# A change to a kernel

A Trainium2 kernel in raw Bass. Each change is traced through the code before it is run; then its result is given, and at the end why.

## The inputs

From the reference program:

~~~python
kernel_name = 'mk_seq_postln_d2_jaxref_r8_6ba805'
~~~

The reference program's inputs, by name, type and shape:

~~~text
L0_attn_inputs: float32 [16, 256, 128]
L0_attn_ln1_g: float32 [128]
L0_attn_ln1_b: float32 [128]
L0_attn_ln2_g: float32 [128]
L0_attn_ln2_b: float32 [128]
L0_attn_tm_mix_k: float32 [128]
L0_attn_tm_mix_v: float32 [128]
L0_attn_tm_mix_r: float32 [128]
L0_attn_tm_Wk: float32 [128, 128]
L0_attn_tm_Wv: float32 [128, 128]
L0_attn_tm_Wr: float32 [128, 128]
L0_attn_time_decay: float32 [128]
L0_attn_time_first: float32 [128]
L0_attn_Wo: float32 [128, 128]
L0_attn_cm_mix_k: float32 [128]
L0_attn_cm_mix_r: float32 [128]
L0_attn_cm_Wk: float32 [128, 512]
L0_attn_cm_Wv: float32 [512, 128]
L0_attn_cm_Wr: float32 [128, 128]
L0_ffn_router_w: float32 [128, 8]
L0_ffn_router_b: float32 [8]
L0_ffn_w1: float32 [8, 128, 1024]
L0_ffn_b1: float32 [8, 1024]
L0_ffn_w2: float32 [8, 512, 128]
L0_ffn_b2: float32 [8, 128]
L1_attn_W_qkv: float32 [128, 384]
L1_attn_qn_w: float32 [128]
L1_attn_kn_w: float32 [128]
L1_attn_W_out: float32 [128, 128]
L1_attn_b_out: float32 [128]
L1_ffn_gamma_x: float32 [128]
L1_ffn_gamma_slot: float32 [128]
L1_ffn_slot_embeds: float32 [8, 64, 128]
L1_ffn_w1: float32 [128, 512]
L1_ffn_w2: float32 [512, 128]
~~~

## The kernel

This version passes the check below. Parts that the changes do not touch are left out, as marked.

~~~python
from contextlib import ExitStack
import concourse.bass as bass
from concourse import mybir
ALU = mybir.AluOpType
ACT = mybir.ActivationFunctionType
F32 = mybir.dt.float32
BF16 = mybir.dt.bfloat16
I32 = mybir.dt.int32
AX = mybir.AxisListType.X
P = 128
U = 2
C_IDENT, C_UPPER, C_BLOCK, C_HEADS = 0, 128, 256, 384
# ... lines 13 to 15 left out
class Chain:
    def __init__(self, eng, sem, turn=0, per_turn=0):
        self.eng, self.sem, self.turn, self.per_turn, self.n = eng, sem, turn, per_turn, 0
# ... lines 19 to 22 left out
    def wait(self, n=None):
        n = self.n if n is None else n
        self.eng.wait_ge(self.sem, self.turn * self.per_turn + n if self.per_turn else n)
    def close(self):
        assert self.n == self.per_turn, f"per_turn should be {self.n}"
def settle(eng, sem, value, passed):
    eng.wait_ge(sem, value)
    eng.sem_inc(passed, 1)
def two_layer_kernel(nc, x_in, vecs_in, rows_in, consts_in, w, out):
    SEQ, T, D = x_in.shape
    NT = T // P
# ... lines 34 to 37 left out
    E, _, GLU = w["w1"].shape
# ... lines 39 to 43 left out
    SLOTS = w["slots"].shape[0]
# ... lines 45 to 52 left out
    with ctx:
# ... lines 54 to 57 left out
        def sem(name, scope=ctx):
            made = scope.enter_context(nc.semaphore(name))
            if scope is rwkv_sems:
                used_semaphores.append(made)
            if scope is expert_sems:
                expert_semaphores.append(made)
            return made
        def pair(name, scope=ctx):
            return [sem(f"{name}{u}", scope) for u in range(U)]
        def sb(name, shape, dt=F32, scope=ctx):
            return scope.enter_context(nc.sbuf_tensor(name, shape, dt))
        banks = ctx.enter_context(nc.psum_tensor("banks", [P, 8, 512], F32))
        def bank(u, k, lo=0, hi=512):
# ... lines 71 to 95 left out
        pool_passed = sem("pool_passed")
# ... lines 97 to 121 left out
        with nc.Block() as block:
# ... lines 123 to 158 left out
            def _(dve):
# ... lines 160 to 164 left out
                c.step(dve.tensor_tensor(U_PLUS_W, NEG_W, vec(V_FIRST), ALU.add))
# ... lines 166 to 180 left out
        def bufs(name, shape, dt=F32, scope=rw):
            return [sb(f"{name}{u}", shape, dt, scope) for u in range(U)]
# ... lines 183 to 240 left out
        def stats(dve, c, i, src, u):
            for j in range(NT):
                c.step(dve.bn_stats(moments[u][:, j, :], src[j]))
            settle(dve, c.sem, i * c.per_turn + c.n, vec_passed)
            for j in range(NT):
                dve.bn_aggr(mean_var[u][:, j, :], moments[u][:, j, :]).then_inc(var_ready[u], 1)
        with nc.Block() as block:
# ... lines 248 to 255 left out
            def _(pe):
                def turn(u, src, done):
                    for j in range(NT):
                        last = pe.transpose(bank(u, 0, j * P, (j + 1) * P), src[:, j, :], ident)
                    last.then_inc(done[u], 1)
# ... lines 261 to 264 left out
                with pe.Fori(0, TURNS) as i:
                    for u in range(U):
                        pe.wait_ge(normed_ready[u], i * 4 + 2)
                        turn(u, normed[u], turned)
# ... lines 269 to 279 left out
                    for u in range(U):
                        pe.wait_ge(normed_ready[u], i * 4 + 4)
                        turn(u, normed[u], turned)
# ... lines 283 to 303 left out
                    for u in range(U):
                        pe.wait_ge(xa_ready[u], i * 2 + 2)
                        turn(u, normed[u], xa_turned)
# ... lines 307 to 315 left out
            def _(act):
                with act.Fori(0, TURNS) as i:
# ... lines 318 to 343 left out
                    for u in range(U):
                        act.wait_ge(xa_turned[u], i + 1)
                        act.activation(xa_cols[u][:, :], bank(u, 0, 0, T), ACT.Copy).then_inc(xa_cols_ready[u], 1)
            @block.gpsimd
            def _(pool):
# ... lines 349 to 352 left out
                with pool.Fori(0, TURNS) as i:
                    c = Chain(pool, pool_rwkv, i, 6)
                    def rstds(u, k, e):
                        pool.wait_ge(var_ready[u], i * 6 + 2 * k)
                        c.step(pool.tensor_tensor(rstd[u][:, :], mean_var[u][:, :, 1], eps[:, e, :], ALU.add))
# ... lines 358 to 362 left out
                    for u in range(U):
                        rstds(u, 2, EPS_TM)
                        pool.wait_ge(x1_ready[u], i + 1)
                        pool.tensor_tensor(x01[u][:, :, :], x0[u][:, :, :], x1[u][:, :, :], ALU.add
# ... lines 367 to 377 left out
            def _(dve):
                dve.wait_ge(borders_set, 3 * U)
                dve.wait_ge(rows_in_sem, 32)
                for u in range(U):
                    dve.sem_inc(x_free[u], 1)
                    dve.sem_inc(logits_saved[u], 1)
                with dve.Fori(0, TURNS) as i:
# ... lines 385 to 396 left out
                    for u in range(U):
# ... lines 398 to 400 left out
                        c.step(dve.tensor_tensor_scan(peak[u][:, 1:T + 1], NEG_W.to_broadcast([P, T]), key,
                                                      -1e38, ALU.add, ALU.max))
                        c.wait()
                        k = c.step(dve.scalar_tensor_tensor(delta[u][:, :], key, vec(V_FIRST), before,
                                                            ALU.add, ALU.subtract))
# ... lines 406 to 411 left out
                    for u in range(U):
# ... lines 413 to 415 left out
                        bb = c.step(dve.tensor_tensor_scan(state[u][:, 1, 1:T + 1], keep[u][:, 1, :],
                                                           take[u][:, 1, :], 0.0, ALU.mult, ALU.add))
                        c.wait(k)
                        aa = c.step(dve.tensor_tensor_scan(state[u][:, 0, 1:T + 1], keep[u][:, 1, :],
                                                           taken[u][:, :], 0.0, ALU.mult, ALU.add))
# ... lines 421 to 428 left out
                        den = c.step(dve.tensor_tensor(frac[u][:, 1, :], frac[u][:, 1, :],
                                                       take[u][:, 0, :], ALU.add))
                        c.wait(num)
                        num = c.step(dve.tensor_tensor(frac[u][:, 0, :], frac[u][:, 0, :],
                                                       value[u][:, :], ALU.add))
# ... lines 434 to 437 left out
                        num = c.step(dve.scalar_tensor_tensor(frac[u][:, 0, :], r_tanh[u][:, :], 1.0,
                                                              frac[u][:, 0, :], ALU.add, ALU.mult))
# ... lines 440 to 442 left out
                    for u in range(U):
                        dve.wait_ge(wo_ready[u], i + 1)
                        dve.tensor_tensor(x1[u][:, :, :], x0[u][:, :, :],
                                          bank(u, 3, 0, T).rearrange("p (j d) -> p j d", d=D),
                                          ALU.add).then_inc(x1_ready[u], 1)
# ... lines 448 to 452 left out
                    for u in range(U):
                        dve.wait_ge(rc_done[u], i + 1)
                        dve.wait_ge(cv_ready[u], i + 1)
                        c.step(dve.scalar_tensor_tensor(
                            gated[u][:, :, :], rc_tanh[u][:, :, :], 1.0,
                            bank(u, 3, 0, T).rearrange("p (j d) -> p j d", d=D), ALU.add, ALU.mult))
                        dve.wait_ge(x01_ready[u], i + 1)
                        c.wait()
                        c.step(dve.scalar_tensor_tensor(gated[u][:, :, :], gated[u][:, :, :], 0.5,
                                                        x01[u][:, :, :], ALU.mult, ALU.add))
# ... lines 463 to 470 left out
                    for u in range(U):
                        dve.wait_ge(logits_ready[u], i + 1)
                        dve.tensor_tensor(logits[:, bass.ds((i * U + u) * NT, NT), :],
                                          bank(u, 0, T, T + NT * E).rearrange("p (j e) -> p j e", e=E),
                                          router_b[:, :].unsqueeze(1).to_broadcast([P, NT, E]),
                                          ALU.add).then_inc(logits_saved[u], 1)
# ... lines 477 to 505 left out
        with nc.Block() as block:
            @block.vector
            def _(dve):
# ... lines 509 to 513 left out
                then(dve.tensor_reduce(best[:, :], logits[:, :, :], AX, ALU.max))
# ... lines 515 to 518 left out
                then(dve.tensor_reduce(best[:, :], candidate[:, :, :], AX, ALU.max))
# ... lines 520 to 524 left out
                then(dve.tensor_tensor_scan(so_far[:, :, :].rearrange("p e t -> p (e t)"), restart,
                                            in_tile[:, :, :].rearrange("p e t -> p (e t)"),
                                            0.0, ALU.mult, ALU.add))
# ... lines 528 to 530 left out
                then(dve.tensor_reduce(tiles_of[:, :], more_than[:, :, :], AX, ALU.add))
                then(dve.tensor_tensor_scan(tiles_end[:, :], restart[:, 1:1 + E], tiles_of[:, :],
                                            0.0, ALU.mult, ALU.add))
# ... lines 534 to 536 left out
                then(dve.tensor_tensor(place[:, :, :], rank, so_far[:, :, :].rearrange("p e t -> p t e"), ALU.add))
                then(dve.tensor_tensor(place[:, :, :], place[:, :, :],
                                       first_row[:, :].unsqueeze(1).to_broadcast(wide), ALU.add))
                then(dve.tensor_tensor(place[:, :, :], place[:, :, :], chosen[:, :, :], ALU.mult))
                then(dve.tensor_reduce(place_sum[:, :], place[:, :, :], AX, ALU.add))
# ... lines 542 to 544 left out
                then(dve.tensor_reduce(expert_f[:, :], ended[:, :, :], AX, ALU.add))
# ... lines 546 to 563 left out
        def bufs(name, shape, dt=F32, scope=ex):
            return [sb(f"{name}{u}", shape, dt, scope) for u in range(U)]
# ... lines 566 to 582 left out
        with nc.Block() as block:
# ... lines 584 to 596 left out
            def _(pe):
# ... lines 598 to 600 left out
                for u in range(U):
                    pe.sem_inc(xg_turned[u], 1)
# ... lines 603 to 633 left out
            def _(act):
                with act.Fori(0, XTILES // U) as i:
                    for u in range(U):
                        act.wait_ge(xg_turned[u], i + 2)
                        act.activation(xg_cols[u][:, :], bank(u, 0, 0, P), ACT.Copy).then_inc(xg_cols_ready[u], 1)
# ... lines 639 to 641 left out
                    for u in range(U):
                        act.wait_ge(hidden_turned[u], i + 1)
                        act.activation(hidden_cols[u][:, :, :].rearrange("p c t -> p (c t)"), bank(u, 3), ACT.Copy
# ... lines 645 to 650 left out
            def _(dve):
                for u in range(U):
                    dve.sem_inc(y_rows_ready[u], 1)
                    dve.sem_inc(y_stored[u], 16)
# ... lines 655 to 670 left out
                    pool.sem_clear(used)
            @block.vector
            def _(dve):
                for used in expert_semaphores[1::2]:
                    dve.sem_clear(used)
        expert_sems.close()
        l1 = ExitStack()
        def bufs(name, shape, dt=F32, scope=l1):
            return [sb(f"{name}{u}", shape, dt, scope) for u in range(U)]
        w_qkv = sb("w_qkv", [P, 3 * D], scope=l1)
        w_out = sb("w_out", [P, D], scope=l1)
        ffn_w1 = sb("ffn_w1", [P, HID], scope=l1)
        ffn_w2 = sb("ffn_w2", [P, HC, D], scope=l1)
        slot_rows = sb("slot_rows", [P, SC, D], scope=l1)
        slot_sq = sb("slot_sq", [P, SC, 2], scope=l1)
        slot_cols = sb("slot_cols", [P, SLOTS], scope=l1)
        square_junk = sb("square_junk", [P, D], scope=l1)
        y_idx = bufs("y_idx", [P, NT], I32)
        y_got = bufs("y_got", [P, NT, D])
        summed = bufs("summed", [P, NT, D])
        moments = bufs("moments_a", [P, NT, 6])
        mean_var = bufs("mean_var_a", [P, NT, 2])
        rstd = bufs("rstd_a", [P, NT])
        summed_e = bufs("summed_e", [P, NT, D])
# ... lines 695 to 700 stand in the diff
        mean_var_b = bufs("mean_var_b", [P, NT, 2])
        rstd_b = bufs("rstd_b", [P, NT])
        xb = bufs("xb", [P, NT, D])
        xb_bias = bufs("xb_bias", [P, NT, D])
        cols = bufs("cols", [P, T])
        junk = bufs("junk", [P, D])
        qk_sq = bufs("qk_sq", [P, 2 * NT])
        qk_rms = bufs("qk_rms", [P, 2 * NT])
        q_rows = bufs("q_rows", [P, NT, D])
        q_cols = bufs("q_cols", [P, T])
        k_rows = bufs("k_rows", [P, NT, D])
        v_rows = bufs("v_rows", [P, NT, N129])
        kv_heads = bufs("kv_heads", [P, D + HEADS])
        norm_inv = bufs("norm_inv", [P, NT, HEADS])
        att = bufs("att", [P, NT, D])
        att_cols = bufs("att_cols", [P, T])
        xc = bufs("xc", [P, NT, D])
        xc_sq = bufs("xc_sq", [P, NT])
        xc_rms = bufs("xc_rms", [P, NT])
        xn = bufs("xn", [P, NT, N129])
        xn_cols = bufs("xn_cols", [P, T])
        slot_peak = bufs("slot_peak", [P, SC], BF16)
        token_peak = bufs("token_peak", [P, NT], BF16)
        slot_shift = bufs("slot_shift", [SC, SC, P], BF16)
        token_shift = bufs("token_shift", [NT, NT, P], BF16)
        dispatch = bufs("dispatch", [P, NT, SLOTS])
        combine = bufs("combine", [P, SC, T])
        slot_inv = bufs("slot_inv", [P, SC])
        slots_n = bufs("slots_n", [P, SC, D])
        slots_cols = bufs("slots_cols", [P, SLOTS])
        act_cols = bufs("act_cols", [P, HC, SLOTS])
        processed = bufs("processed", [P, SC, N129])
        out_inv = bufs("out_inv", [P, NT])
        final = bufs("final", [P, NT, D])
        ident_bf = sb("ident_bf", [P, P], BF16, scope=l1)
        slot_sq_ready = sem("slot_sq_ready", l1)
        slot_rms_ready = sem("slot_rms_ready", l1)
        slot_rows_ready = sem("slot_rows_ready", l1)
        slot_turned = sem("slot_turned", l1)
        slot_cols_ready = sem("slot_cols_ready", l1)
        ones_set = sem("ones_set", l1)
        mix_read = sem("mix_read", l1)
        vec_slots = sem("vec_slots", l1)
        pool_slots = sem("pool_slots", l1)
# ... lines 745 to 751 stand in the diff
            xn_cols_ready by_slot_ready slot_peak_ready slot_peak_turned slot_shift_ready
            by_token_ready token_peak_ready by_token_shifted dispatch_ready token_peak_turned
            token_shift_ready by_slot_shifted combine_ready slots_ready slots_n_ready slots_turned
            slots_cols_ready hid_ready gelu_ready proc_ready processed_ready mix_ready
            final_ready final_stored""".split()
        S = {n: pair(n, l1) for n in names}
        STEPS_LOOPED = 2 * ((SEQ - 4) // 2)
        last_looped = STEPS_LOOPED
        def pipeline(eng, step):
            def place(turn, k):
                return k % 2, turn + k // 2
            for s in range(-3, 1):
                step(lambda k, s=s: place(0, s + k), live(s))
            with eng.Fori(0, STEPS_LOOPED // 2) as i:
                for s in (1, 2):
                    step(lambda k, s=s: place(i, s + k), "GEAFB")
            for s in range(last_looped + 1, SEQ + 1):
                step(lambda k, s=s: place(0, s + k), live(s))
        def live(s):
            return "".join(part for part, k in (("G", 3), ("E", 2), ("A", 1), ("F", 0), ("B", -1)) if 0 <= s + k < SEQ)
        def tile_of(u, n):
            return bass.ds((n * 2 + u) * NT, NT)
        LT, L = banks[:, 2:4, :], banks[:, 4:6, :]
        def by_slot(s):
# ... lines 776 to 778 left out
        with nc.Block() as block:
            @block.sync
            def _(sp):
                sp.dma_start(w_qkv[:, :], w["W_qkv"]).then_inc(layer1_w_sem, 16)
                sp.dma_start(w_out[:, :], w["W_out"]).then_inc(layer1_w_sem, 16)
# ... lines 784 to 786 left out
                def step(at, parts):
                    if "B" in parts:
                        u, n = at(-1)
                        sp.wait_ge(S["final_ready"][u], n * NT + NT)
                        sp.dma_start(out_rows[bass.ds(n * 2 + u, 1)].squeeze(0), final[u][:, :, :]
                                     ).then_inc(S["final_stored"][u], 16)
                pipeline(sp, step)
                for u in range(U):
                    sp.wait_ge(S["final_stored"][u], 16 + 16 * TURNS)
            @block.tensor
            def _(pe):
                def turn(dst, src, u, done):
                    for j in range(NT):
                        last = pe.transpose(dst[:, j * P:(j + 1) * P], src[u][:, j, 0:D], ident)
                    last.then_inc(S[done][u], 1)
                def step(at, parts):
                    a, f, b = "A" in parts, "F" in parts, "B" in parts
                    ua, na = at(1)
                    uf, nf = at(0)
                    ub, nb = at(-1)
                    def hidden_chunks(chunks):
                        for c in chunks:
                            if c >= 2:
                                pe.wait_ge(S["gelu_ready"][ub], nb * HC + c - 1)
                            pe.matmul(banks[:, 6 + c % 2, :], ffn_w1[:, c * P:(c + 1) * P], slots_cols[ub][:, :],
                                      start=True, stop=True).then_inc(S["hid_ready"][ub], 1)
                    def process(slots):
                        for s in slots:
                            for c in range(HC):
                                last = pe.matmul(banks[:, 6, s * D:(s + 1) * D], act_cols[ub][:, c, s * P:(s + 1) * P],
# ... lines 817 to 824 stand in the diff
                        hidden_chunks((0, 1))
# ... lines 826 to 837 stand in the diff
                            last = pe.matmul(by_slot(s), slot_cols[:, s * P:(s + 1) * P], xn_cols[uf][:, :],
                                             start=(s % 2 == 0), stop=False, skip_group_check=True)
                        last.then_inc(S["by_slot_ready"][uf], 1)
                    if b:
                        hidden_chunks((2, 3))
                    if f:
                        pe.wait_ge(S["slot_peak_ready"][uf], nf + 1)
                        pe.transpose(peak_turned[0:SC, :], slot_peak[uf][:, :], ident_bf[:, :]
                                     ).then_inc(S["slot_peak_turned"][uf], 1)
                    if a:
                        pe.wait_ge(S["q_rows_ready"][ua], na * NT + NT)
                        pe.wait_ge(S["k_rows_ready"][ua], na + 1)
                        pe.wait_ge(S["v_rows_ready"][ua], na + 1)
                        turn(banks[:, 0, :], q_rows, ua, "q_turned")
                        for j in range(NT):
                            last = pe.matmul(banks[:, 1, 0:N129], k_rows[ua][:, j, :], v_rows[ua][:, j, :],
                                             start=(j == 0), stop=(j == NT - 1))
                        last.then_inc(S["kv_sum_ready"][ua], 1)
                    if f:
                        pe.wait_ge(S["slot_shift_ready"][uf], nf + 1)
                        for j in range(NT):
                            last = pe.matmul(banks[:, 4 + j, :], xn_cols[uf][:, j * P:(j + 1) * P], slot_cols[:, :],
                                             start=True, stop=False, skip_group_check=True)
                        last.then_inc(S["by_token_ready"][uf], 1)
                    if b:
                        pe.wait_ge(S["gelu_ready"][ub], nb * HC + HC)
                        process((0, 1))
                    if f:
                        pe.wait_ge(S["token_peak_ready"][uf], nf + 1)
# ... lines 867 to 871 left out
                    if a:
                        pe.wait_ge(S["q_cols_ready"][ua], na + 1)
                        pe.wait_ge(S["kv_heads_ready"][ua], na * 2 + 2)
                        for j in range(NT):
                            last = pe.matmul(banks[:, 1, j * (D + HEADS):(j + 1) * (D + HEADS)],
                                             q_cols[ua][:, j * P:(j + 1) * P], kv_heads[ua][:, :],
                                             start=True, stop=True)
                        last.then_inc(S["att_ready"][ua], 1)
                    if b:
                        process((2, 3)).then_inc(S["proc_ready"][ub], 1)
                    if f:
                        pe.wait_ge(S["dispatch_ready"][uf], nf * NT + NT)
                        pe.transpose(token_turned[0:NT, :], token_peak[uf][:, :], ident_bf[:, :]
                                     ).then_inc(S["token_peak_turned"][uf], 1)
                    if a:
                        pe.wait_ge(S["att_rows_ready"][ua], na + 1)
                        turn(banks[:, 0, :], att, ua, "att_turned")
                    if b:
                        pe.wait_ge(S["processed_ready"][ub], nb + 1)
                        for j in range(NT):
                            for s in range(SC):
                                last = pe.matmul(banks[:, 7, j * N129:(j + 1) * N129],
                                                 combine[ub][:, s, j * P:(j + 1) * P], processed[ub][:, s, :],
                                                 start=(s == 0), stop=(s == SC - 1))
                        last.then_inc(S["mix_ready"][ub], 1)
                    if f:
                        pe.wait_ge(S["token_shift_ready"][uf], nf + 1)
                        shift = token_shift[uf][:, :, :].rearrange("c j p -> c (j p)")
                        for s in range(SC):
# ... lines 901 to 913 stand in the diff
                            for j in range(NT):
# ... lines 915 to 920 stand in the diff
                        for s in range(SC):
                            last = pe.transpose(banks[:, 2, s * P:(s + 1) * P], slots_n[uf][:, s, :], ident)
                        last.then_inc(S["slots_turned"][uf], 1)
                pe.wait_ge(slot_rows_ready, SC)
                for s in range(SC):
                    last = pe.transpose(banks[:, 0, s * P:(s + 1) * P], slot_rows[:, s, :], ident)
                last.then_inc(slot_turned, 1)
                pe.wait_ge(slot_cols_ready, 1)
                pe.wait_ge(layer1_w_sem, 16 * 5)
                pipeline(pe, step)
            @block.scalar
            def _(act):
                act.wait_ge(layer1_w_sem, 16 * 5)
                for s in range(SC):
                    act.activation(square_junk[:, :], slot_rows[:, s, :], ACT.Square,
                                   accum_out=slot_sq[:, s, 0:1]).then_inc(slot_sq_ready, 1)
                    act.wait_ge(slot_sq_ready, s + 1)
                act.wait_ge(slot_turned, 1)
                act.activation(slot_cols[:, :], banks[:, 0, :], ACT.Copy).then_inc(slot_cols_ready, 1)
                def step(at, parts):
                    a, f, b = "A" in parts, "F" in parts, "B" in parts
                    ua, na = at(1)
                    uf, nf = at(0)
                    ub, nb = at(-1)
                    def gelus(chunks):
                        for c in chunks:
# ... lines 947 to 955 stand in the diff
                        act.wait_ge(S["xn_turned"][uf], nf + 1)
                        act.activation(xn_cols[uf][:, :], banks[:, 4, 0:T], ACT.Copy).then_inc(S["xn_cols_ready"][uf], 1)
                    if a:
# ... lines 959 to 970 stand in the diff
                        act.wait_ge(S["q_turned"][ua], na + 1)
                        act.activation(q_cols[ua][:, :], banks[:, 0, 0:T], ACT.Relu, scale=vec(V_QN)
                                       ).then_inc(S["q_cols_ready"][ua], 1)
                    if f:
                        act.wait_ge(S["by_token_shifted"][uf], nf + 1)
                        for j in range(NT):
                            act.activation(dispatch[uf][:, j, :], banks[:, 4 + j, :], ACT.Exp
                                           ).then_inc(S["dispatch_ready"][uf], 1)
                    if a:
                        act.wait_ge(S["att_turned"][ua], na + 1)
                        act.activation(att_cols[ua][:, :], banks[:, 0, 0:T], ACT.Copy).then_inc(S["att_cols_ready"][ua], 1)
                    if f:
# ... lines 983 to 998 stand in the diff
                for u in range(U):
                    pool.memset(v_rows[u][:, :, D:D + 1], 1.0).then_inc(ones_set, 1)
                    pool.memset(xn[u][:, :, D:D + 1], 1.0).then_inc(ones_set, 1)
                    pool.memset(processed[u][:, :, D:D + 1], 1.0).then_inc(ones_set, 1)
                c = Chain(pool, pool_slots)
                pool.wait_ge(slot_sq_ready, SC)
                c.step(pool.tensor_scalar(slot_sq[:, :, 1], slot_sq[:, :, 0], 1e-24, 1.0 / D, ALU.max, ALU.mult))
                c.wait()
                pool.tensor_tensor(slot_sq[:, :, 0], slot_sq[:, :, 1], neg_half[:, 0:SC], ALU.pow
                                   ).then_inc(slot_rms_ready, 1)
                def gather(u, n):
                    settle(pool, S["idx_ready"][u], n + 1, pool_passed)
                    for j in range(NT):
                        pool.indirect_dma_start(y_got[u][:, j, :], None, sorted_y,
                                                bass.IndirectOffsetOnAxis(ap=y_idx[u][:, j:j + 1], axis=0)
                                                ).then_inc(S["y_gathered"][u], 16)
                def step(at, parts):
                    a, b = "A" in parts, "B" in parts
                    ua, na = at(1)
                    def to_rstd(u, var_sem, value, mv, dst, done, c):
                        pool.wait_ge(var_sem, value)
                        c.step(pool.tensor_tensor(dst[u][:, :], mv[u][:, :, 1], eps[:, EPS_LN, :], ALU.add))
                        c.wait()
                        pool.tensor_tensor(dst[u][:, :], dst[u][:, :], neg_half[:, 0:NT], ALU.pow).then_inc(done, 1)
                    if "G" in parts:
                        gather(*at(3))
                    if "F" in parts:
                        u, n = at(0)
                        pool.wait_ge(S["xc_ready"][u], n * NT + NT)
                        pool.wait_ge(S["mix_added"][u], n + 1)
                        pool.tensor_tensor(x_kept[u][:, :, :], xc[u][:, :, :], zeros[:, :].unsqueeze(1).to_broadcast([P, NT, D]),
                                           ALU.add).then_inc(S["kept"][u], 1)
                    if a:
                        c = Chain(pool, pool_a[ua], na, 3)
                        pool.wait_ge(S["xb_ready"][ua], na * NT + NT)
# ... lines 1034 to 1040 stand in the diff
                        pool.tensor_tensor(qk_rms[ua][:, :], qk_rms[ua][:, :], neg_half[:, 0:2 * NT], ALU.pow
                                           ).then_inc(S["qk_rms_ready"][ua], 1)
                    if "E" in parts:
                        u, n = at(2)
                        to_rstd(u, S["var_e"][u], n * NT + NT, mean_var_e, rstd_e, S["rstd_e"][u],
                                Chain(pool, pool_e[u], n, 1))
                    if a:
                        to_rstd(ua, S["var_a"][ua], na * NT + NT, mean_var, rstd, S["rstd_a"][ua], c)
                        settle(pool, S["xc_sq_ready"][ua], na * NT + NT, pool_passed)
                        c.step(pool.tensor_scalar(xc_rms[ua][:, :], xc_sq[ua][:, :], 1e-24, 1.0 / D,
                                                  ALU.max, ALU.mult))
                        c.wait()
                        pool.tensor_tensor(xc_rms[ua][:, :], xc_rms[ua][:, :], neg_half[:, 0:NT], ALU.pow
                                           ).then_inc(S["xc_rms_ready"][ua], 1)
                        c.close()
                    if b:
                        u, n = at(-1)
                        to_rstd(u, S["var_b"][u], n * NT + NT, mean_var_b, rstd_b, S["rstd_b"][u],
                                Chain(pool, pool_b[u], n, 1))
                for u in range(U):
                    pool.wait_ge(y_stored[u], 16 + 16 * (XTILES // U))
                pipeline(pool, step)
            @block.vector
            def _(dve):
                p = Chain(dve, vec_slots)
                p.step(dve.tensor_copy(ident_bf[:, :], ident))
                dve.wait_ge(slot_rms_ready, 1)
                for s in range(SC):
                    dve.scalar_tensor_tensor(slot_rows[:, s, :], slot_rows[:, s, :], slot_sq[:, s, 0:1],
                                             rows[:, R_GS, :], ALU.mult, ALU.mult).then_inc(slot_rows_ready, 1)
                dve.wait_ge(ones_set, 3 * U)
                p.wait()
                dve.sem_inc(mix_read, 1)
                for u in range(U):
                    dve.sem_inc(S["final_stored"][u], 16)
                    dve.sem_inc(S["mix_added"][u], 1)
                def stats_of(c, src, moments, mean_var, done):
                    for j in range(NT):
                        c.step(dve.bn_stats(moments[:, j, :], src[:, j, :]))
                    settle(dve, c.sem, c.turn * c.per_turn + c.n, vec_passed)
                    for j in range(NT):
                        dve.bn_aggr(mean_var[:, j, :], moments[:, j, :]).then_inc(done, 1)
                def normalised(dst, src, mean_var, rstd, done):
                    for j in range(NT):
                        dve.tensor_scalar(dst[:, j, :], src[:, j, :], mean_var[:, j, 0:1],
                                          rstd[:, j:j + 1], ALU.subtract, ALU.mult).then_inc(done, 1)
                def indices(u, n):
                    dve.tensor_copy(y_idx[u][:, :], slot_of[:, tile_of(u, n)]).then_inc(S["idx_ready"][u], 1)
                def step(at, parts):
                    a, f, b = "A" in parts, "F" in parts, "B" in parts
                    ua, na = at(1)
                    uf, nf = at(0)
                    ub, nb = at(-1)
                    ca = Chain(dve, vec_a[ua], na, 7)
                    cf = Chain(dve, vec_f[uf], nf, 1)
                    cb = Chain(dve, vec_b[ub], nb, 5)
                    e = "E" in parts
                    ue, ne = at(2)
# ... lines 1099 to 1104 stand in the diff
                                          AX, ALU.max, negate=True).then_inc(S["slot_peak_ready"][uf], 1)
                        dve.wait_ge(S["slot_peak_turned"][uf], nf + 1)
                        dve.tensor_tensor(slot_shift[uf][:, :, :],
                                          consts[0:SC, C_DIAG:C_DIAG + SC].unsqueeze(2).to_broadcast([SC, SC, P]),
                                          peak_turned[0:SC, :].unsqueeze(1).to_broadcast([SC, SC, P]),
                                          ALU.mult).then_inc(S["slot_shift_ready"][uf], 1)
                    if a:
                        dve.wait_ge(S["qk_rms_ready"][ua], na + 1)
                        for j in range(NT):
                            dve.tensor_scalar(q_rows[ua][:, j, :], banks[:, j, 0:D], qk_rms[ua][:, j:j + 1],
                                              None, ALU.mult).then_inc(S["q_rows_ready"][ua], 1)
                        for j in range(NT):
                            ca.step(dve.scalar_tensor_tensor(k_rows[ua][:, j, :], banks[:, j, D:2 * D],
                                                             qk_rms[ua][:, NT + j:NT + j + 1], rows[:, R_KN, :],
                                                             ALU.mult, ALU.mult))
                        ca.wait()
                        dve.tensor_scalar(k_rows[ua][:, :, :], k_rows[ua][:, :, :], 0.0, None, ALU.max
                                          ).then_inc(S["k_rows_ready"][ua], 1)
                    if e:
                        dve.wait_ge(S["y_gathered"][ue], ne * 16 * NT + 16 * NT)
                        ce.step(dve.tensor_tensor(summed_e[ue][:, :, :], xa[:, tile_of(ue, ne), :],
                                                  y_got[ue][:, :, :], ALU.add))
                        ce.wait()
                        stats_of(ce, summed_e[ue], moments_e[ue], mean_var_e[ue], S["var_e"][ue])
                        ce.close()
                    if f:
                        dve.wait_ge(S["by_token_ready"][uf], nf + 1)
                        dve.tensor_reduce(token_peak[uf][:, :], L, AX, ALU.max, negate=True
                                          ).then_inc(S["token_peak_ready"][uf], 1)
                    if a:
                        dve.wait_ge(S["kv_sum_ready"][ua], na + 1)
# ... lines 1136 to 1140 left out
                        dve.wait_ge(S["att_ready"][ua], na + 1)
                        ca.step(dve.tensor_scalar(norm_inv[ua][:, :, :], o[:, :, D:D + HEADS], 1e-6, None, ALU.add))
# ... lines 1143 to 1153 left out
                    if e:
                        dve.wait_ge(S["rstd_e"][ue], ne + 1)
                        normalised(xb[ue], summed_e[ue], mean_var_e[ue], rstd_e[ue], S["xb_ready"][ue])
                    if f:
                        dve.wait_ge(S["token_peak_turned"][uf], nf + 1)
                        dve.tensor_tensor(token_shift[uf][:, :, :],
                                          consts[0:NT, C_DIAG:C_DIAG + NT].unsqueeze(2).to_broadcast([NT, NT, P]),
                                          token_turned[0:NT, :].unsqueeze(1).to_broadcast([NT, NT, P]),
                                          ALU.mult).then_inc(S["token_shift_ready"][uf], 1)
                    if b:
                        o = banks[:, 7, 0:NT * N129].rearrange("p (j n) -> p j n", n=N129)
                        dve.wait_ge(S["mix_ready"][ub], nb + 1)
                        dve.wait_ge(S["kept"][ub], nb + 1)
                        cb.step(dve.reciprocal(out_inv[ub][:, :], o[:, :, D]))
                        cb.wait()
                        for j in range(NT):
                            last = dve.scalar_tensor_tensor(summed_b[ub][:, j, :], o[:, j, 0:D], out_inv[ub][:, j:j + 1],
                                                            x_kept[ub][:, j, :], ALU.mult, ALU.add)
                            cb.step(last)
                        cb.wait()
                        dve.sem_inc(mix_read, 1)
                        dve.sem_inc(S["mix_added"][ub], 1)
                        stats_of(cb, summed_b[ub], moments_b[ub], mean_var_b[ub], S["var_b"][ub])
                        cb.close()
                    if a:
                        dve.wait_ge(S["wout_ready"][ua], na + 1)
                        dve.wait_ge(S["xb_bias_ready"][ua], na + 1)
                        ca.step(dve.tensor_tensor(summed[ua][:, :, :], xb_bias[ua][:, :, :],
                                                  banks[:, 1, 0:T].rearrange("p (j d) -> p j d", d=D), ALU.add))
                        ca.wait()
                        stats_of(ca, summed[ua], moments[ua], mean_var[ua], S["var_a"][ua])
                    if f:
                        s = banks[:, 4:6, P:P + 2 * N129].rearrange("p b (c n) -> p b c n", n=N129)
                        inv = slot_inv[uf][:, :].rearrange("p (b c) -> p b c", b=2)
                        dve.wait_ge(S["slots_ready"][uf], nf + 1)
                        cf.step(dve.reciprocal(inv, s[:, :, :, D]))
                        cf.wait()
                        dve.tensor_tensor(slots_n[uf][:, :, :].rearrange("p (b c) d -> p b c d", b=2),
                                          s[:, :, :, 0:D], inv.unsqueeze(3).to_broadcast([P, 2, 2, D]), ALU.mult
                                          ).then_inc(S["slots_n_ready"][uf], 1)
                        cf.close()
                    if a:
                        dve.wait_ge(S["rstd_a"][ua], na + 1)
                        normalised(xc[ua], summed[ua], mean_var[ua], rstd[ua], S["xc_ready"][ua])
                    if a:
                        dve.wait_ge(S["xc_rms_ready"][ua], na + 1)
                        for j in range(NT):
                            dve.scalar_tensor_tensor(xn[ua][:, j, 0:D], xc[ua][:, j, :], xc_rms[ua][:, j:j + 1],
                                                     rows[:, R_GX, :], ALU.mult, ALU.mult
                                                     ).then_inc(S["xn_ready"][ua], 1)
                        ca.close()
                    if b:
                        dve.wait_ge(S["final_stored"][ub], nb * 16 + 16)
                        dve.wait_ge(S["rstd_b"][ub], nb + 1)
                        normalised(final[ub], summed_b[ub], mean_var_b[ub], rstd_b[ub], S["final_ready"][ub])
                pipeline(dve, step)
        l1.close()
# ... lines 1211 to 1255 left out
~~~

## The check

Each version is built for the chip and then run in the instruction-level simulator with its race detector on. The run must end, and the outputs must be finite and agree with the reference within bounds. A version can fail by a data race, a semaphore race, a deadlock, NaN or inf, wrong values, a read of memory that it has not written, or a refusal by the build. The simulator fills memory that was never written with NaN and refuses most reads of bytes that still belong to an earlier tile. The race detector takes semaphore waits and drains, with what follows from them, as order. Queue order serves between TensorE's matmuls and transposes, except in the row-tile case below; on another engine it does not order a compute instruction's write after an earlier compute instruction's read, whatever the distance. It also counts as data races, when nothing orders them, two engines on one PSUM bank and 32-partition quadrant, reads included; two matmuls from different row tiles of one tiling mode into one bank and quadrant; and two Pool instructions in which different Q7 cores both read or both write the same 16 partitions, the cores being counted from each operand's start partition. A wait on an engine's compute instruction covers its earlier compute instructions. Most reads of SBUF or PSUM bytes last written under another tensor's name are refused, padding included.

## Change 1, to the kernel above

~~~diff
--- before.py
+++ after.py
@@ -695,6 +695,7 @@
         moments_e = bufs("moments_e", [P, NT, 6])
         mean_var_e = bufs("mean_var_e", [P, NT, 2])
         rstd_e = bufs("rstd_e", [P, NT])
+        qk_squares = bufs("qk_squares", [P, NT, 2 * D])
         x_kept = bufs("x_kept", [P, NT, D])
         summed_b = bufs("summed_b", [P, NT, D])
         moments_b = bufs("moments_b", [P, NT, 6])
@@ -745,7 +746,7 @@
         vec_a, vec_f, vec_b = pair("vec_a", l1), pair("vec_f", l1), pair("vec_b", l1)
         pool_a, pool_b, pool_e = pair("pool_a", l1), pair("pool_b", l1), pair("pool_e", l1)
         vec_e = pair("vec_e", l1)
-        names = """idx_ready y_gathered var_a rstd_a var_b rstd_b var_e rstd_e kept mix_added xb_ready xb_bias_ready xb_turned xb_cols_ready
+        names = """idx_ready y_gathered var_a rstd_a var_b rstd_b var_e rstd_e qk_squared kept mix_added xb_ready xb_bias_ready xb_turned xb_cols_ready
             qk_ready qk_sq_ready qk_rms_ready q_rows_ready k_rows_ready v_rows_ready
             q_turned q_cols_ready kv_sum_ready kv_heads_ready att_ready att_rows_ready att_turned
             att_cols_ready wout_ready xc_ready xc_sq_ready xc_rms_ready xn_ready xn_turned
@@ -817,8 +818,11 @@
                                                  ffn_w2[:, c, :], start=(c == 0), stop=(c == HC - 1))
                         return last
                     if a:
-                        pe.wait_ge(S["xb_ready"][ua], na * NT + NT)
-                        turn(banks[:, 0, :], xb, ua, "xb_turned")
+                        pe.wait_ge(S["xb_cols_ready"][ua], na + 1)
+                        for j in range(NT):
+                            last = pe.matmul(banks[:, j, 0:3 * D], cols[ua][:, j * P:(j + 1) * P], w_qkv[:, :],
+                                             start=True, stop=True)
+                        last.then_inc(S["qk_ready"][ua], 1)
                     if b:
                         pe.wait_ge(S["slots_cols_ready"][ub], nb + 1)
                         pe.wait_ge(mix_read, nb * 2 + ub + 1)
@@ -826,12 +830,6 @@
                     if f:
                         pe.wait_ge(S["xn_ready"][uf], nf * NT + NT)
                         turn(banks[:, 4, :], xn, uf, "xn_turned")
-                    if a:
-                        pe.wait_ge(S["xb_cols_ready"][ua], na + 1)
-                        for j in range(NT):
-                            last = pe.matmul(banks[:, j, 0:3 * D], cols[ua][:, j * P:(j + 1) * P], w_qkv[:, :],
-                                             start=True, stop=True)
-                        last.then_inc(S["qk_ready"][ua], 1)
                     if f:
                         pe.wait_ge(S["xn_cols_ready"][uf], nf + 1)
                         for s in range(SC):
@@ -901,13 +899,6 @@
                             last = pe.matmul(by_slot(s), ones_bf[0:NT, :], shift,
                                              start=False, stop=True, skip_group_check=True)
                         last.then_inc(S["by_slot_shifted"][uf], 1)
-                    if a:
-                        pe.wait_ge(S["att_cols_ready"][ua], na + 1)
-                        for j in range(NT):
-                            last = pe.matmul(banks[:, 1, j * D:(j + 1) * D],
-                                             att_cols[ua][:, j * P:(j + 1) * P], w_out[:, :],
-                                             start=True, stop=True)
-                        last.then_inc(S["wout_ready"][ua], 1)
                     if f:
                         for s in range(SC):
                             dst = banks[:, 4 + s // 2, P + (s % 2) * N129:P + (s % 2 + 1) * N129]
@@ -915,6 +906,17 @@
                                 last = pe.matmul(dst, dispatch[uf][:, j, s * P:(s + 1) * P], xn[uf][:, j, :],
                                                  start=(j == 0), stop=(j == NT - 1))
                         last.then_inc(S["slots_ready"][uf], 1)
+                    if a:
+                        pe.wait_ge(S["att_cols_ready"][ua], na + 1)
+                        for j in range(NT):
+                            last = pe.matmul(banks[:, 1, j * D:(j + 1) * D],
+                                             att_cols[ua][:, j * P:(j + 1) * P], w_out[:, :],
+                                             start=True, stop=True)
+                        last.then_inc(S["wout_ready"][ua], 1)
+                    ue, ne = at(2)
+                    if "E" in parts:
+                        pe.wait_ge(S["xb_ready"][ue], ne * NT + NT)
+                        turn(banks[:, 0, :], xb, ue, "xb_turned")
                     if f:
                         pe.wait_ge(S["slots_n_ready"][uf], nf + 1)
                         pe.wait_ge(S["combine_ready"][uf], nf + 1)
@@ -947,9 +949,6 @@
                             act.wait_ge(S["hid_ready"][ub], nb * HC + c + 1)
                             act.activation(act_cols[ub][:, c, :], banks[:, 6 + c % 2, :], ACT.Gelu
                                            ).then_inc(S["gelu_ready"][ub], 1)
-                    if a:
-                        act.wait_ge(S["xb_turned"][ua], na + 1)
-                        act.activation(cols[ua][:, :], banks[:, 0, 0:T], ACT.Copy).then_inc(S["xb_cols_ready"][ua], 1)
                     if b:
                         gelus((0, 1))
                     if f:
@@ -959,12 +958,8 @@
                         act.wait_ge(S["qk_ready"][ua], na + 1)
                         act.activation(v_rows[ua][:, :, 0:D], banks[:, 0:2, 2 * D:3 * D], ACT.Copy
                                        ).then_inc(S["v_rows_ready"][ua], 1)
-                        for j in range(NT):
-                            for m in range(2):
-                                n = m * NT + j
-                                act.activation(junk[ua][:, :], banks[:, j, m * D:(m + 1) * D], ACT.Square,
-                                               accum_out=qk_sq[ua][:, n:n + 1]).then_inc(S["qk_sq_ready"][ua], 1)
-                                act.wait_ge(S["qk_sq_ready"][ua], na * 2 * NT + j * 2 + m + 1)
+                        act.activation(qk_squares[ua][:, :, :], banks[:, 0:2, 0:2 * D], ACT.Square
+                                       ).then_inc(S["qk_squared"][ua], 1)
                     if b:
                         gelus((2, 3))
                     if a:
@@ -983,16 +978,20 @@
                         act.wait_ge(S["by_slot_shifted"][uf], nf + 1)
                         act.activation(combine[uf][:, :, :].rearrange("p (b c) t -> p b (c t)", b=2), LT, ACT.Exp
                                        ).then_inc(S["combine_ready"][uf], 1)
+                    if "E" in parts:
+                        ue, ne = at(2)
+                        act.wait_ge(S["xb_turned"][ue], ne + 1)
+                        act.activation(cols[ue][:, :], banks[:, 0, 0:T], ACT.Copy).then_inc(S["xb_cols_ready"][ue], 1)
+                    if f:
+                        act.wait_ge(S["slots_turned"][uf], nf + 1)
+                        act.activation(slots_cols[uf][:, :], banks[:, 2, :], ACT.Copy
+                                       ).then_inc(S["slots_cols_ready"][uf], 1)
                     if a:
                         act.wait_ge(S["xc_ready"][ua], na * NT + NT)
                         for j in range(NT):
                             act.activation(junk[ua][:, :], xc[ua][:, j, :], ACT.Square,
                                            accum_out=xc_sq[ua][:, j:j + 1]).then_inc(S["xc_sq_ready"][ua], 1)
                             act.wait_ge(S["xc_sq_ready"][ua], na * NT + j + 1)
-                    if f:
-                        act.wait_ge(S["slots_turned"][uf], nf + 1)
-                        act.activation(slots_cols[uf][:, :], banks[:, 2, :], ACT.Copy
-                                       ).then_inc(S["slots_cols_ready"][uf], 1)
                 pipeline(act, step)
             @block.gpsimd
             def _(pool):
@@ -1034,7 +1033,7 @@
                         pool.tensor_tensor(xb_bias[ua][:, :, :], xb[ua][:, :, :],
                                            rows[:, R_BOUT, :].unsqueeze(1).to_broadcast([P, NT, D]), ALU.add
                                            ).then_inc(S["xb_bias_ready"][ua], 1)
-                        settle(pool, S["qk_sq_ready"][ua], na * 2 * NT + 2 * NT, pool_passed)
+                        settle(pool, S["qk_sq_ready"][ua], na + 1, pool_passed)
                         c.step(pool.tensor_scalar(qk_rms[ua][:, :], qk_sq[ua][:, :], 1.0 / D, 1e-6,
                                                   ALU.mult, ALU.add))
                         c.wait()
@@ -1099,6 +1098,11 @@
                     ce = Chain(dve, vec_e[ue], ne, 3)
                     if "G" in parts:
                         indices(*at(3))
+                    if a:
+                        dve.wait_ge(S["qk_squared"][ua], na + 1)
+                        dve.tensor_reduce(qk_sq[ua][:, :].rearrange("p (m j) -> p j m", j=NT),
+                                          qk_squares[ua][:, :, :].rearrange("p j (m d) -> p j m d", d=D),
+                                          AX, ALU.add).then_inc(S["qk_sq_ready"][ua], 1)
                     if f:
                         dve.wait_ge(S["by_slot_ready"][uf], nf + 1)
                         dve.tensor_reduce(slot_peak[uf][:, :], LT.rearrange("p b (c t) -> p (b c) t", t=T),
~~~

### Trace

1. The hunks, in diff order:
 - Allocation: new pair `qk_squares` [P, NT, 2*D] fp32.
 - Names: new semaphore pair `qk_squared`.
 - PE, top of step: the `xb` turn into bank 0 is replaced by the QKV matmul into banks 0 and 1, waiting on `xb_cols_ready`.
 - PE: the old QKV block after the `xn` turn is removed.
 - PE: the `wout` matmul (bank 1) moves behind the `slots` matmuls (banks 4, 5). A new E block then turns `xb` of sequence s+2 into bank 0.
 - ACT: the copy to `cols` leaves the step's top. The accumulating squares become one Square of banks 0:2 into `qk_squares`.
 - ACT: the E copy to `cols` and the `slots_cols` copy now stand before the `xc` squares.
 - Pool: the `qk_sq_ready` wait becomes `na + 1`.
 - DVE: a new `tensor_reduce` of `qk_squares` into `qk_sq`.

2. Shapes. `banks[:, 0:2, ...]` against `v_rows[:, :, 0:D]` gives NT = 2; the three-way column split of a bank with P-wide transposes fits D = 128. Each `qk_squares` is 2·256·4 = 2048 bytes, 4 KiB for the pair. The total cannot be formed from the printed lines. ACT may read PSUM and write SBUF, and the reduce is SBUF to SBUF. Its input is [P, 2, 2, 128] and its output `"p (m j) -> p j m"` is [P, 2, 2] with index m·NT + j, the same `n = m * NT + j` as before. Pool's `qk_rms` and the consumers `qk_rms[:, j]` and `[:, NT + j]` agree with it.

3. Are the new names written before they are read? ACT fills all of `qk_squares[ua]`, then raises `qk_squared`; DVE waits `na + 1` and reads. One reduce raises `qk_sq_ready` once per turn, so `na + 1` fits. For the next use of the same parity, ACT's rewrite follows `qk_ready`, whose PE stream earlier waited on `q_rows_ready`, which DVE raises after the reduce. DVE's rewrite of `qk_sq` follows its own wait on `qk_rms_ready`, raised after Pool's read. Closed.

4. Does the PE `q_turned` write to bank 0 outrun ACT's Square? PE waits on `q_rows_ready`. That needs `qk_rms_ready`, then `qk_sq_ready`, then `qk_squared`, so the Square and the earlier `v_rows` read are covered. DVE's reads of banks 0 and 1 follow the same chain, so ACT and DVE do not meet in a bank there.

5. Deadlock. DVE now stops at the top on `qk_squared`. ACT reaches it after `gelus((0, 1))`, `xn_turned` and `qk_ready`. PE supplies these from `xb_cols_ready`, `slots_cols_ready`, `mix_read` and `xn_ready`, all products of the previous step. The E turn waits on `xb_ready[ue]`, which DVE raises before it needs `wout_ready`. ACT's `slots_turned` wait needs `slots_n_ready`, which DVE raises before its `rstd_a` wait. No cycle shows.

6. The `slots` matmuls lose the `att_cols_ready` wait ahead of them. Their banks 4 and 5 were read by the dispatch Exp, and PE has waited on `dispatch_ready` at `nf * NT + NT`. The placement of `peak_turned` and `token_turned` is left out, but PE has waited on both shift semaphores. Nothing is lost here.

7. Bank 0 under the new E turn. In step s = -2, live is G and E; bank 0 held the slot transposes, whose ACT read is closed by `pe.wait_ge(slot_cols_ready, 1)`. With A live, the last reader is the `att_cols` copy, and PE waits on `att_cols_ready` before `wout`. Next step's QKV matmul waits on `xb_cols_ready`, so the `cols` copy has left bank 0. Bank 0 is sound.

8. Bank 1 under the moved QKV matmul. Its last reader is DVE's `summed` with `banks[:, 1, 0:T]`. What orders that read before the next `pe.matmul(banks[:, j, 0:3 * D]...)` with j = 1? In the old order PE passed `pe.wait_ge(S["xn_ready"][uf], nf * NT + NT)` first, and DVE raises `xn_ready` after `summed`. That wait now stands behind the matmul.

9. Middle trip, s = 1. In step 0, PE ran `wout`, the E turn, then waited on `slots_n_ready`. DVE issues `slots_n` after `ca.wait()` on `summed`, so this wait covers the bank 1 read. The order survives wherever the previous step had F.

10. First trips. `live(-1)`: G takes 2, E takes 1, A takes 0, while F would take -1 and is absent. In step -1 PE therefore runs `wout` for sequence 0, waits on `xb_ready[1] >= 2`, turns `xb` and leaves the step; the `slots_n_ready` wait is under `if f`. Step 0 has A for sequence 1 (u = 1, n = 0): PE waits on `xb_cols_ready[1] >= 1` and writes bank 1, columns 0 to 383.

11. Could `xb_cols_ready` carry the order? It comes from ACT's `cols` copy, which follows `xb_turned`. Before it ACT in step -1 waited on `qk_ready`, `q_turned` and `att_turned`, all of which precede `wout`. The `xb_ready` source is `normalised(xb[ue], ...)`, which DVE issues before `dve.wait_ge(S["wout_ready"][ua], na + 1)` and `summed`. ACT's `xc_ready` wait, which would follow `summed`, comes after the `cols` copy. Pool's `xb_bias_ready` runs to DVE and not back to PE. No path remains.

12. So DVE's read of bank 1, columns 0 to 255, and PE's write of the same columns are unordered. The PSUM page of the Trainium skill says that TensorE writes and VectorE reads on one bank and quadrant must be kept apart by semaphores, since the hardware neither stalls nor arbitrates. Even if the read usually finishes during the ACT copy, timing supplies no order.

13. The last trips: from s = 0 on every A step also has F, so the `slots_n_ready` wait covers the following step. The gap is the prologue alone, but it is met on every run.

14. Weighing: shapes, counts, bank 0, the `qk_squares` reuse and deadlock close. The bank 1 read of `summed` for sequence 0 against the QKV matmul of sequence 1 stays open from step -1 to step 0. The forecast is a data race on PSUM bank 1, ahead of any consequence in the values.

Verdict before the run: it fails with a data race (chance of passing: 5 in 100).

### Result

The version failed with a data race.

~~~text
PsumBankConflict: PSUM bank conflict (core 0): PE WRITE(banks) and the earlier DVE READ(banks) both use PSUM bank 1, partitions 0-31, and nothing orders them: the earlier instruction is DVE instruction #795 and engine PE is only synchronized with DVE instructions through #794.
Prior Instruction I-2486 : DVE TensorTensor wait:S[xb_bias_ready0]>=1 out=[dt.float32@summed0_set:[[256, 128], [1, 256]]] in=[dt.float32@xb_bias0_set:[[256, 128], [1, 256]], dt.float32@banks_set+512:[[4096, 128], [1, 256]]] op=AluOpType.add  update:S[vec_a0]++1
Current Instruction I-1370 :  PE Matmult out=[dt.float32@banks_set+512:[[4096, 128], [1, 384]]] in=[dt.float32@w_qkv_set:[[384, 128], [1, 384]], dt.float32@cols1_set+128:[[256, 128], [1, 128]]] start_tensor_calc=True stop_tensor_calc=True tile_size=(128, 128) tile_position=(0, 0)  update:S[qk_ready1]++1
~~~

## Trying a fix

Step 12 found this, with steps 10 and 11: DVE's I-2486 reads bank 1, columns 0 to 255, for `summed0`; PE's I-1370 writes columns 0 to 383 from `cols1`. DVE #795 is that read, and PE is ordered only through #794.

~~~diff
--- before.py
+++ after.py
@@ -819,4 +819,6 @@
                         return last
                     if a:
+                        if f:
+                            pe.wait_ge(S["var_a"][uf], nf * NT + NT)
                         pe.wait_ge(S["xb_cols_ready"][ua], na + 1)
                         for j in range(NT):
~~~

`var_a` of sequence s is raised by `bn_aggr` after `ca.wait()` on `summed`, so reaching `nf * NT + NT` closes the bank 1 read before the QKV matmul of sequence s+1. In step 0 it asks `var_a[0]` for 2; in step -1 F is absent and no earlier read exists. DVE raises the count in the previous step, needing only `wout_ready` and `xb_bias_ready`, so no cycle appears. A fault behind this one, in a left-out line, remains the main risk. Chance of passing: 88 in 100.

The patched version passed the check.

The run confirms that `pe.wait_ge(S["var_a"][uf], nf * NT + NT)` closes the race; the patched version was not run on a chip. The patch cures the fault. In step 0 it also holds the bank 0 matmul, and waits for the statistics after the read; a wait ahead of the j = 1 matmul would do. In later steps the `slots_n_ready` wait of the step before already covers this count, since DVE issues `bn_aggr` before `slots_n`. The forecast's "needing only `wout_ready` and `xb_bias_ready`" is false: DVE first passes that step's earlier waits, such as `qk_rms_ready`.

## Why change 1 failed

The deciding rule is in the PSUM page of the Trainium skill: a TensorE write and a VectorE read of one bank and quadrant need a semaphore between them. Before the change, `pe.wait_ge(S["xn_ready"][uf], nf * NT + NT)` ahead of the QKV matmul supplied it. So did `xb_cols_ready`: ACT's `cols` copy for sequence 1 then stood in step 0, behind the `xc_ready` wait of step -1, which follows `summed`. The change moved that copy ahead of the `xc_ready` wait and the QKV matmul ahead of the `xn_ready` wait, so both paths were lost. A chip has no stall there and raises `PSUM_COLLISION` with wrong data if the two overlap; not run, and the intervening ACT copy may often hide it.

The trace in hindsight. The forecast was right, and by the right cause. Steps 8 to 11 decided it: the lost `xn_ready` wait, the `cols` copy that no longer follows `xc_ready`, the cover that `slots_n_ready` gives once F runs, and the gap from step -1 to step 0. Step 2 left the SBUF total open, and step 6 touches left-out lines; the patched version, which keeps `qk_squares` and the new order, settles space, deadlock and the other banks for the simulator.

To carry over. When a PSUM-writing matmul moves ahead of a wait in a software pipeline, find every path of waits that ordered the bank's last reader, those through another engine's copy included, and retrace the prologue steps in which a conditional part carrying the substitute wait does not run.
